# A change to a kernel

A Trainium2 kernel in raw Bass. Each change is traced through the code before it is run; then its result is given, and at the end why.

## The inputs

From the reference program:

~~~python
kernel_name = 'mk_conv_attn_hybrid_d4_conv_nhwc128_c0e06e'
~~~

The reference program's inputs, by name, type and shape:

~~~text
x: float32 [4, 64, 64, 128]
L0_conv_w_qkv: float32 [128, 384]
L0_conv_b_qkv: float32 [384]
L0_conv_w_dw: float32 [384, 1, 3, 3]
L0_conv_b_dw: float32 [384]
L0_conv_pconv_off_w: float32 [4, 32, 32, 3, 3]
L0_conv_w_off: float32 [4, 18, 128]
L0_conv_b_off: float32 [4, 18]
L0_conv_pconv_mask_w: float32 [32, 32, 3, 3]
L0_conv_w_mask: float32 [9, 128]
L0_conv_b_mask: float32 [9]
L0_conv_w_proj: float32 [128, 128]
L0_conv_b_proj: float32 [128]
L1_conv_w_qkv: float32 [128, 384]
L1_conv_w_out: float32 [128, 128]
L1_conv_b_out: float32 [128]
L1_conv_ln_scale: float32 [128]
L2_attn_Wq: float32 [128, 128]
L2_attn_bq: float32 [128]
L2_attn_Wk: float32 [128, 128]
L2_attn_bk: float32 [128]
L2_attn_Wv: float32 [128, 128]
L2_attn_bv: float32 [128]
L2_ffn_gate_w: float32 [64, 128]
L2_ffn_gate_b: float32 [64]
L2_ffn_weight1: float32 [64, 129, 512]
L2_ffn_weight2: float32 [64, 513, 128]
L3_attn_W: float32 [384, 128]
L3_attn_b: float32 [384]
L3_ffn_sigma: float32 [16]
L3_ffn_phi: float32 [4096, 16]
L3_ffn_M_u: float32 [4, 3, 128, 128]
L3_ffn_M_phi_plus: float32 [4, 16, 128, 128]
L3_ffn_M_phi_minus: float32 [4, 16, 128, 128]
L3_ffn_log_weights: float32 [4]
L3_ffn_gumbel: float32 [4]
~~~

## The kernel

This version passes the check below. Parts that the changes do not touch are left out, as marked.

~~~python
from contextlib import ExitStack
import numpy as np
import concourse.bass as bass
from concourse import mybir
F32 = mybir.dt.float32
F32R = mybir.dt.float32r
U32 = mybir.dt.uint32
I32 = mybir.dt.int32
ALU = mybir.AluOpType
ACT = mybir.ActivationFunctionType
AX = mybir.AxisListType.X
P = 128
BATCH, H, W, C = 4, 64, 64, 128
N = H * W
NT = N // P
GROUPS, HC, TAPS = 4, 32, 9
# ... lines 17 to 21 left out
NG = N // 512
OFFS = 2 * GT + TAPS
# ... lines 24 to 27 left out
CH = 64
# ... lines 29 to 31 left out
class Stage:
# ... lines 33 to 45 left out
    def sb(self, name, shape, dt=F32):
        return self.ctx.enter_context(self.nc.sbuf_tensor(f"{self.name}_{name}", shape, dt))
    def psum(self, name, shape):
        return self.ctx.enter_context(self.nc.psum_tensor(f"{self.name}_{name}", shape, F32))
    def sem(self, name):
        self.sems.append(self.nc.alloc_semaphore(f"{self.name}_{name}"))
        return self.sems[-1]
class Chain:
    def __init__(self, eng, sem, gate, base=0):
        self.eng, self.sem, self.gate, self.base, self.n = eng, sem, gate, base, 0
    def __call__(self, instruction):
        self.n += 1
        instruction.then_inc(self.sem, 1)
        hold(self.eng, self.sem, self.base + self.n, self.gate)
# ... lines 60 to 63 left out
def inverse_root(dve, step, root, var, scratch):
    step(dve.reciprocal(root, root))
    step(dve.tensor_tensor(scratch, root, root, ALU.mult))
    step(dve.tensor_tensor(scratch, scratch, var, ALU.mult))
    step(dve.tensor_scalar(scratch, scratch, -0.5, 1.5, ALU.mult, ALU.add))
    step(dve.tensor_tensor(root, root, scratch, ALU.mult))
def token_norm(dve, step, gate, src, dst, stats, mv, ve, root, scratch, eps, s_var, s_std, round_):
    for t in range(NT):
        ins = dve.bn_stats(stats[:, t, :], src[:, t, :])
    step(ins)
    for t in range(NT):
        ins = dve.bn_aggr(mv[:, t, :], stats[:, t, :])
    step(ins)
    step(dve.tensor_scalar(ve, mv[:, :, 1], eps, None, ALU.add))
    dve.sem_inc(s_var, 1)
    hold(dve, s_std, round_, gate)
    inverse_root(dve, step, root, ve, scratch)
    for t in range(NT):
        ins = dve.tensor_scalar(dst[:, t, :], src[:, t, :], mv[:, t, 0:1], root[:, t:t + 1], ALU.subtract, ALU.mult)
    step(ins)
def first_layers(nc, A, x, x_chan, records, meta, mid, mid_chan, out):
    AHEAD = 4
# ... lines 86 to 89 left out
    with ExitStack() as ctx:
        st = Stage(nc, ctx, "l01")
        area = st.sb("area", [P, AREA])
        id_s = st.sb("id", [P, P])
        gm_s = st.sb("gm", [P, P])
        ones = st.sb("ones", [1, P])
# ... lines 96 to 112 left out
        wq_s = st.sb("wq", [P, 3 * C])
# ... lines 114 to 131 left out
        done = [st.sb(f"done{i}", [P, C]) for i in range(2)]
# ... lines 133 to 151 left out
        lst = late[:, 12 * NT:18 * NT].rearrange("p (t k) -> p t k", k=6)
        lmv = late[:, 18 * NT:20 * NT].rearrange("p (t k) -> p t k", k=2)
        lve, lrt, lsc = (late[:, (20 + i) * NT:(21 + i) * NT] for i in range(3))
        NB = 4
        ps = [st.psum(f"ps{i}", [P, 512]) for i in range(NB)]
        ps_s = st.psum("pss", [P, 512])
# ... lines 158 to 173 left out
        diag = rec[:, 2:4, :, :].rearrange("p r k d -> p (r k d)")[:, 2 * N:2 * N + 8 * P].rearrange("p (t c) -> p t c", c=P)
# ... lines 175 to 179 left out
        s_const = st.sem("const")
        s_zero = st.sem("zero")
        s_first = st.sem("first")
# ... lines 183 to 243 left out
        s_gate = st.gates()
# ... lines 245 to 262 left out
        def added(t):
            return (scored(t + 2) if t + 2 < TILES else begun(TILES) + ADDS * (t + 2 - TILES)) + ADDS
        def summed(t):
            return begun(t + 1)
# ... lines 267 to 282 left out
        def taken(jobs, n):
            return sum(1 for j in jobs[:n] if j[0] != "offs")
        def after(jobs, kind, at=NG - 1):
# ... lines 286 to 304 left out
        block = ctx.enter_context(nc.Block())
# ... lines 306 to 476 left out
        def _(pe):
# ... lines 478 to 545 left out
            def linear(b):
                for slot in range(LG):
# ... lines 548 to 561 left out
                    for n, (kind, g, own) in enumerate(lj):
# ... lines 563 to 590 left out
                        if kind == "o":
# ... lines 592 to 594 left out
                            for t in range(4):
                                i = 4 * g + t
                                last = pe.matmul(bank[:, t * P:t * P + P], l_chan[:, i * P:i * P + P], mix, start=True, stop=True)
# ... lines 598 to 614 left out
        def _(act):
# ... lines 616 to 711 left out
            def turned(t):
                act.wait_ge(s_att, t + 1)
                act.activation(att_c[:, :], ps_a, ACT.Copy).then_inc(s_attc, 1)
            def store(t):
                act.wait_ge(s_dve, added(t))
                act.dma_start(mid[t // NT, t % NT * P:t % NT * P + P, :], done[t % 2][:, :]).then_inc(s_done[t % 2], 16)
# ... lines 718 to 739 left out
        def _(dve):
# ... lines 741 to 743 left out
            def moments(values, chain, ready, start, per, stat):
                for g in range(NG):
                    dve.wait_ge(ready, start + per * g)
# ... lines 747 to 752 left out
            def variance(chain, gsum, var, b):
# ... lines 754 to 758 left out
                dve.sem_inc(var, 1)
# ... lines 760 to 778 left out
            def points(b):
                pj = plan(b)
                img = (q_img, k_img, v_img if b else v_img0)
                def finished(f):
                    if f == 0:
                        step_a(margin(0, H))
                    dve.sem_inc(a_dw, 1)
# ... lines 786 to 790 left out
                def shifts(g):
                    n = [j[0:2] for j in pj].index(("offs", g))
                    dve.wait_ge(a_job, jobbed(b) + n + 1)
                    dve.tensor_tensor(off[:, 4 * g:4 * g + 4, :], ps[n % NB][:, :].rearrange("p (t k) -> p t k", k=P)[:, :, 0:OFFS],
                                      bo_s[:, :].unsqueeze(1).broadcast_to([P, 4, OFFS]), ALU.add).then_inc(a_offs, 1)
# ... lines 796 to 804 left out
                def located(part, t0, t1, work, rows, weights):
# ... lines 806 to 809 left out
                    if part == 0:
# ... lines 811 to 813 left out
                        dve.sem_inc(a_point, 1)
# ... lines 815 to 832 left out
                for slot in range(PG):
# ... lines 834 to 837 left out
                    if slot == 4:
                        scaling(step_a, a_std, a_nm, b)
                        dve.tensor_scalar(wn_s[:, :], wq_s[:, :], sc[:, 2:3], None, ALU.mult).then_inc(a_norm, 1)
# ... lines 841 to 846 left out
                    if slot == 5:
                        dve.wait_ge(a_bias, b + 1)
                        dve.tensor_tensor(bn_s[:, :], ps_s[:, 2:5], bq_s[:, :], ALU.add).then_inc(a_norm, 1)
                    if slot == 7 and b == 0:
# ... lines 851 to 865 left out
                        dve.wait_ge(a_act, taken(pj, after(pj, "qt", 0)))
                        for t in range(AHEAD):
                            dve.tensor_copy(row[t][:, GT:QUERY], early_w[:, t, :])
                            step_a(dve.tensor_copy(row[t][:, 0:GT].bitcast(U32), early[6].bitcast(U32)[:, t, :]))
                            dve.sem_inc(s_row[t], 16)
                        filtered_whole(0, q_img, BOTTOM, 3, TAPS)
                        step_a(margin(Y, H))
                        dve.sem_inc(a_dw, 3)
# ... lines 874 to 899 left out
                    if slot == 34:
                        dve.sem_inc(a_meta, 1)
                    yield
            def linear(b):
# ... lines 904 to 907 left out
                for slot in range(LG):
# ... lines 909 to 914 left out
                    if slot == 11:
# ... lines 916 to 918 left out
                        dve.sem_inc(l_kmax, 1)
# ... lines 920 to 922 left out
                    if slot == 20:
                        step_l(dve.tensor_tensor(q, q, hm.unsqueeze(3).broadcast_to(per), ALU.subtract))
                        dve.sem_inc(l_qmax, 1)
                    if slot == 23:
                        dve.wait_ge(l_qexp, b + 1)
                        step_l(dve.tensor_reduce(hs, q, AX, ALU.add))
                        step_l(dve.reciprocal(hsum, hsum))
                        step_l(dve.tensor_scalar(hsum, hsum, float(HC) ** -0.5, None, ALU.mult))
                    if slot == 24:
                        step_l(dve.tensor_tensor(q, q, hs.unsqueeze(3).broadcast_to(per), ALU.mult))
                        dve.sem_inc(l_qdone, 1)
                    if slot == 31:
# ... lines 935 to 940 left out
                        dve.sem_inc(l_blk, 1)
                    if slot == 33:
# ... lines 943 to 945 left out
                        step_l(dve.tensor_scalar(mix, ps_c[:, P:2 * P], ksum[:, :], 1.0 / N, ALU.mult, ALU.mult))
                        dve.scalar_tensor_tensor(mix, bl_s, float(HC) ** 0.5 / 4, mix, ALU.mult, ALU.add).then_inc(l_mixc, 1)
                    if slot == 44:
                        dve.wait_ge(l_act, b * LJ + LJ)
                        for t in range(NT):
                            ins = dve.bn_stats(lst[:, t, :], k_t[:, t, :])
                        step_l(ins)
                    if slot == 45:
                        for t in range(NT):
                            ins = dve.bn_aggr(lmv[:, t, :], lst[:, t, :])
                        step_l(ins)
                        step_l(dve.tensor_scalar(lve, lmv[:, :, 1], 1e-5, None, ALU.add))
                        dve.sem_inc(l_lvar, 1)
                        step_l(dve.tensor_copy(ls_p, ls_s))
                    if slot == 46:
                        dve.wait_ge(l_lstd, b + 1)
                        inverse_root(dve, step_l, lrt, lve, lsc)
                        for t in range(NT):
                            ins = dve.tensor_scalar(fin[:, t, :], k_t[:, t, :], lmv[:, t, 0:1], lrt[:, t:t + 1], ALU.subtract, ALU.mult)
                        step_l(ins)
                        step_l(dve.tensor_tensor(fin, fin, ls_p.unsqueeze(1).broadcast_to([P, NT, C]), ALU.mult))
                        step_l(dve.tensor_tensor(fin, fin, l_tok, ALU.add))
                        dve.sem_inc(l_fin, 1)
                    yield
            def add(t, step):
# ... lines 971 to 979 left out
                step(dve.tensor_tensor(done[t % 2][:, :], ps_p, res[t % 2][:, :], ALU.add))
                step(dve.tensor_tensor(done[t % 2][:, :], done[t % 2][:, :], bo0_s[:, :], ALU.add))
                dve.transpose(turned_t[:, :].rearrange("p (j s) -> p j s", s=HC),
                              done[t % 2][:, :].rearrange("p (j s) -> p j s", s=HC)).then_inc(s_dve, 1)
# ... lines 984 to 986 left out
            for t in range(TILES):
                s, two = t % AHEAD, t % 2
                step = Chain(dve, s_dve, s_gate[2], begun(t))
                held = rec[:, 2 * two:2 * two + 2, :, :].rearrange("p r k d -> p (r k) d")
                view = held.rearrange("p (g k) (c d) -> p g (k c) d", k=TAPS, c=CORNERS)
                asked = ps_q.rearrange("p (g o d) -> p g o d", o=1, d=HC)
                keys, values = view[:, :, :, 0:HC], view[:, :, :, HC:2 * HC]
# ... lines 994 to 997 left out
                for h in range(2):
                    dve.wait_ge(s_rec[2 * two + h], 16 * HT * (t // 2 + 1))
                step(dve.tensor_tensor(keys, keys, asked.broadcast_to([P, GROUPS, TAPS * CORNERS, HC]), ALU.mult))
                step(dve.tensor_reduce(flat, held.rearrange("p k (c d) -> p (k c) d", c=CORNERS)[:, :, 0:HC], AX, ALU.add))
                step(dve.tensor_tensor(flat, flat, wgt, ALU.mult))
                step(dve.tensor_reduce(score[:, :], dots[:, :, :], AX, ALU.add))
                dve.tensor_reduce(low[:, :], score[:, :].rearrange("p (g k) -> p g k", k=TAPS), AX, ALU.min).then_inc(s_dve, 1)
                step.n += 1
                assert step.base + step.n == scored(t)
                if t >= 2:
                    add(t - 2, step)
                    assert step.base + step.n == added(t - 2)
                dve.wait_ge(s_exp, t + 1)
                step(dve.reciprocal(inverse, total[:, :]))
                step(dve.tensor_tensor(share.rearrange("p (g k) -> p g k", k=TAPS), prob[:, :].rearrange("p (g k) -> p g k", k=TAPS),
                                       inverse.unsqueeze(2).broadcast_to([P, GROUPS, TAPS]), ALU.mult))
                step(dve.tensor_tensor(ps_w.rearrange("p (k c) -> p k c", c=CORNERS), wgt.rearrange("p (k c) -> p k c", c=CORNERS),
                                       share.unsqueeze(2).broadcast_to([P, GT, CORNERS]), ALU.mult))
                step(dve.tensor_tensor(values, values, ps_w.rearrange("p (g m) -> p g m", g=GROUPS).unsqueeze(3).broadcast_to(
                    [P, GROUPS, TAPS * CORNERS, HC]), ALU.mult))
                dve.tensor_reduce(att_t[two][:, :].rearrange("p (g d) -> p g d", g=GROUPS),
                                  values.rearrange("p g m d -> p g d m"), AX, ALU.add).then_inc(s_dve, 1)
                step.n += 1
                assert step.base + step.n == summed(t)
                if t < TILES - 1:
                    next(side)
                    next(side)
            step = Chain(dve, s_dve, s_gate[2], begun(TILES))
            for t in (TILES - 2, TILES - 1):
                add(t, step)
                assert step.base + step.n == added(t)
            next(side)
            next(side)
            whole(linear(BATCH - 1))
EXPERTS, HIDDEN = 64, 512
HCH = HIDDEN // P
# ... lines 1034 to 1044 stand in the diff
        wv_s = st.sb("wv", [P, C])
# ... lines 1046 to 1058 stand in the diff
        lst = st.sb("lst", [P, NT, 6])
        lmv = st.sb("lmv", [P, NT, 2])
        lve = st.sb("lve", [P, NT])
        lrt = st.sb("lrt", [P, NT])
        lsc = st.sb("lsc", [P, NT])
        ps = [st.psum(f"ps{i}", [P, 512]) for i in range(6)]
        ps_s = st.psum("pss", [P, 512])
        ps_t = st.psum("pst", [P, 512])
        s_const = st.sem("const")
        s_x = [st.sem(f"x{b}") for b in range(BATCH)]
        s_job = st.sem("job")
        s_act = st.sem("act")
        s_v = st.sem("v")
        s_var = st.sem("var")
        s_std = st.sem("std")
        s_one = st.sem("one")
        s_two = st.sem("two")
        s_diag = st.sem("diag")
        s_scaled = st.sem("scaled")
        s_wkv = st.sem("wkv")
        s_peak = st.sem("peak")
# ... lines 1080 to 1090 stand in the diff
            return [(kind, b, g, "act") for kind in ("u2", "log") for g in range(NG)]
# ... lines 1092 to 1098 stand in the diff
            return sum(j[3] == who for j in jobs[:n + 1])
        ROUND = {key: i + 1 for i, key in enumerate((("one", 0), ("one", 1), ("two", 0), ("one", 2), ("two", 1), ("one", 3), ("two", 2), ("two", 3)))}
        block = ctx.enter_context(nc.Block())
        def tiles(dram, b):
            return dram[bass.ds(b, 1), :, :].rearrange("o (t p) c -> (o p) t c", p=P)
        @block.sync
        def _(sp):
            for dst, src in ((id_s, ident), (wq_s, wq_t), (wk_s, wk), (wv_s, wv), (gw_s, gate_t)):
# ... lines 1107 to 1112 stand in the diff
                for r in (slice(0, P // 2), slice(P // 2, P)):
                    sp.dma_start(toks[r, b, :, :], tiles(x, b)[r, :, :]).then_inc(s_x[b], 16)
            sp.wait_ge(s_pooled, BATCH)
        @block.tensor
        def _(pe):
            pe.wait_ge(s_const, 10 * 16)
            for n, (kind, b, g, _) in enumerate(jobs):
                bank = ps[n % NB]
                if n >= NB:
                    who = jobs[n - NB][3]
                    pe.wait_ge(s_act if who == "act" else s_v, taken(n - NB, who))
                if g == 0:
                    if kind == "u":
# ... lines 1126 to 1147 stand in the diff
                        last = pe.matmul(bank[:, t * P:t * P + P], chan[b % 2][:, i * P:i * P + P], wkv[:, :], start=True, stop=True)
                if kind == "log":
                    e = slice(EXPERTS * (b % 2), EXPERTS * (b % 2) + EXPERTS)
                    last = pe.matmul(bank[e, :], gw_s[:, :], chan[b % 2][:, g * 512:g * 512 + 512], start=True, stop=True)
                if kind == "pt":
                    for t in range(4):
# ... lines 1154 to 1166 stand in the diff
        def _(act):
            act.wait_ge(s_const, 10 * 16)
            def root(k):
                act.wait_ge(s_var, k)
                act.activation(lrt[:, :], lve[:, :], ACT.Sqrt).then_inc(s_std, 1)
            def exponent(pair):
                act.wait_ge(s_peak, pair + 1)
                act.activation(picks[:, pair, :], picks[:, pair, :], ACT.Exp, bias=peak[:, :], accum_out=total[:, :]).then_inc(s_exp, 1)
            root(1)
# ... lines 1176 to 1191 stand in the diff
                act.wait_ge(s_job, n + 1)
                bank = ps[n % NB]
# ... lines 1194 to 1242 stand in the diff
                    dve.wait_ge(s_job, n + 1)
                    t4 = toks[:, b, 4 * g:4 * g + 4, :].rearrange("p t c -> p (t c)")
                    step(dve.tensor_tensor(t4, t4, ps[n % NB][:, :], ALU.add))
                    dve.sem_inc(s_v, 1)
            def chosen(pair):
                logit = picks[:, pair, :]
                dve.wait_ge(s_act, taken(AT["log", 2 * pair + 1, NG - 1], "act"))
# ... lines 1250 to 1258 stand in the diff
                step(dve.tensor_scalar(logit, logit, total[:, :], None, ALU.mult))
                dve.sem_inc(s_pick, 1)
            def summed(pair):
                dve.wait_ge(s_pool, pair * 2 + 2)
# ... lines 1263 to 1291 stand in the diff
        st = Stage(nc, ctx, "l2b")
        QUADS = EXPERTS // 4
        RING = 4
        w1_s = [st.sb(f"w1{i}", [P, 4, HIDDEN]) for i in range(RING)]
        w2_s = [st.sb(f"w2{i}", [P, 4, HCH, C]) for i in range(RING)]
        b1_s = st.sb("b1", [EXPERTS, HIDDEN])
        b2_s = st.sb("b2", [EXPERTS, C])
        pool_s = st.sb("pool", [P, EXPERTS, 32])
        sel = st.sb("sel", [EXPERTS, EXPERTS, 32])
        act_h = [st.sb(f"act_h{i}", [P, HCH, P]) for i in range(2)]
        act_t = [st.sb(f"act_t{i}", [P, HCH, P]) for i in range(2)]
        res_q = st.sb("res_q", [P, QUADS, C])
        res = st.sb("res", [P, BATCH, C])
        id_s = st.sb("id", [P, P])
        ps_h = [st.psum(f"psh{i}", [P, 512]) for i in range(2)]
        ps_t = [st.psum(f"pst{i}", [P, 512]) for i in range(2)]
        ps_o = [st.psum(f"pso{i}", [P, C]) for i in range(2)]
        ps = ps_h + ps_t
        s_const = st.sem("const")
        s_zero = st.sem("zero")
        s_pad = st.sem("pad")
        s_w1 = [st.sem(f"w1{i}") for i in range(RING)]
        s_w2 = [st.sem(f"w2{i}") for i in range(RING)]
        s_h = st.sem("h")
        s_gelu = st.sem("gelu")
        s_t = st.sem("t")
        s_tc = st.sem("tc")
        s_o = st.sem("o")
        s_oc = st.sem("oc")
        s_res = st.sem("res")
        s_job = st.sem("job")
        s_add = st.sem("add")
        s_out = st.sem("out")
        JOBS = NT // 2
        block = ctx.enter_context(nc.Block())
        def tiles(dram, b):
            return dram[b, :, :].rearrange("(t p) c -> p t c", p=P)
        @block.sync
        def _(sp):
            sp.dma_start(id_s[:, :], ident).then_inc(s_const, 16)
# ... lines 1332 to 1349 left out
            for pair in range(BATCH // 2):
                for part in range(4):
                    sp.wait_ge(s_add, pair * JOBS + (part + 1) * JOBS // 4)
                    t = slice(part * NT // 4, part * NT // 4 + NT // 4)
                    for h in range(2):
                        sp.dma_start(tiles(out, 2 * pair + h)[:, t, :], toks[:, 2 * pair + h, t, :]).then_inc(s_out, 16)
            sp.wait_ge(s_out, 16 * 4 * BATCH)
        @block.tensor
        def _(pe):
            pe.wait_ge(s_const, 48)
            pe.wait_ge(s_pad, 3)
            def hidden(q):
# ... lines 1362 to 1367 left out
                for j in range(4):
                    mm = pe.matmul(ps_h[q % 2][32 * j:32 * j + 32, :], pool_s[:, 4 * q + j, :], w1_s[r][:, j, :],
                                   start=False, stop=True, tile_position=(0, 32 * j))
                mm.then_inc(s_h, 1)
            def turn(q):
# ... lines 1373 to 1375 left out
                for k in range(HCH):
                    mm = pe.transpose(ps_t[q % 2][:, k * P:k * P + P], act_h[q % 2][:, k, :], id_s[:, :])
                mm.then_inc(s_t, 1)
            def answer(q):
# ... lines 1380 to 1386 left out
                for k in range(HCH):
                    for j in range(4):
                        mm = pe.matmul(ps_o[q % 2][32 * j:32 * j + 32, :], act_t[q % 2][:, k, 32 * j:32 * j + 32], w2_s[r][:, j, k, :],
                                       start=False, stop=k == HCH - 1, tile_position=(0, 32 * j))
                mm.then_inc(s_o, 1)
# ... lines 1392 to 1399 left out
            for pair in range(BATCH // 2):
                for g in range(JOBS):
# ... lines 1402 to 1404 left out
                    for t in range(2):
                        i = 2 * g + t
                        mm = pe.matmul(ps[n % 4][:, t * 2 * C:t * 2 * C + 2 * C], pick[:, pair, i * P:i * P + P],
                                       res[:, 2 * pair:2 * pair + 2, :].rearrange("p b c -> p (b c)"), start=True, stop=True)
                    mm.then_inc(s_job, 1)
        @block.scalar
        def _(act):
            for q in range(QUADS):
                act.wait_ge(s_h, q + 1)
                if q >= 2:
                    act.wait_ge(s_t, q - 1)
                act.activation(act_h[q % 2][:, :, :].rearrange("p k m -> p m k"), ps_h[q % 2][:, :].rearrange("p (m k) -> p m k", k=HCH),
                               ACT.Gelu).then_inc(s_gelu, 1)
        @block.gpsimd
        def _(pool):
            pool.memset(res[:, :, :], 0.0).then_inc(s_zero, 1)
        @block.vector
        def _(dve):
            dve.memset(pool_s[:, :, :], 0.0).then_inc(s_pad, 1)
            dve.wait_ge(s_pad, 1)
            dve.tensor_copy(pool_s[:, :, 0:BATCH], pooled[:, :, :].rearrange("p b e -> p e b")).then_inc(s_pad, 1)
            dve.wait_ge(s_const, 48)
            dve.tensor_copy(sel[:, :, :], id_s[0:EXPERTS, 0:EXPERTS].unsqueeze(2).broadcast_to([EXPERTS, EXPERTS, 32])).then_inc(s_pad, 1)
            def copy(q):
                dve.wait_ge(s_t, q + 1)
                if q >= 2:
                    dve.wait_ge(s_o, q - 1)
                dve.tensor_copy(act_t[q % 2][:, :, :].rearrange("p k m -> p (k m)"), ps_t[q % 2][:, :]).then_inc(s_tc, 1)
            def keep(q):
                dve.wait_ge(s_o, q + 1)
                dve.tensor_copy(res_q[:, q, :], ps_o[q % 2][:, :]).then_inc(s_oc, 1)
            for q in range(QUADS + 1):
                if q < QUADS:
                    copy(q)
                if q >= 1:
                    keep(q - 1)
            for pair in range(BATCH // 2):
                for g in range(JOBS):
                    n = pair * JOBS + g
                    dve.wait_ge(s_job, n + 1)
                    sums = toks[:, 2 * pair:2 * pair + 2, 2 * g:2 * g + 2, :]
                    dve.tensor_tensor(sums, sums, ps[n % 4][:, :].rearrange("p (t b c) -> p b t c", t=2, b=2), ALU.add).then_inc(s_add, 1)
def choose_candidate(nc, log_weights, gumbel, sigma, m_u, tile_in, chunk_in, wgt, sg, mats_u, tile_mask, chunk_mask):
    with ExitStack() as ctx:
        st = Stage(nc, ctx, "l3c")
# ... lines 1450 to 1463 left out
        s_root = st.sem("root")
# ... lines 1465 to 1467 left out
        block = ctx.enter_context(nc.Block())
        @block.sync
        def _(sp):
            for dst, src in ((z, bcast(log_weights, P)), (gu, bcast(gumbel, P)), (sg, bcast(sigma, P)), (cin, chunk_in)):
                sp.dma_start(dst[:, :], src).then_inc(s_in, 16)
            sp.dma_start(tin[:, :, :], tile_in).then_inc(s_in, 16)
            for i in range(SIZES):
                sp.dma_start(mu[:, i, :, :], m_u[i].rearrange("k d e -> d k e")).then_inc(s_mat[i], 16)
            sp.wait_ge(s_end, 1)
        @block.scalar
        def _(act):
            act.wait_ge(s_z, 1)
            act.activation(soft[:, :], z[:, :], ACT.Exp, bias=peak[:, :], accum_out=total[:, :]).then_inc(s_exp, 1)
            for _ in range(2):
                act.activation(sg[:, :], sg[:, :], ACT.Sqrt).then_inc(s_root, 1)
                act.wait_ge(s_root, _ + 1)
        @block.vector
        def _(dve):
# ... lines 1486 to 1490 left out
            dve.sem_inc(s_z, 1)
# ... lines 1492 to 1514 left out
            dve.sem_inc(s_end, 1)
def causal_attention_layer(nc, x, w_t, b_qk, b_v, causal, ident, tile_mask, mats_u, m_plus, m_minus, wgt, sg, mats, resid, normal, phi, dft_x, phi_hat, x_hat):
    V1 = C + 1
    with ExitStack() as ctx:
        st = Stage(nc, ctx, "l3a")
        toks = [st.sb(f"tok{i}", [P, NT, C]) for i in range(2)]
        chans = [st.sb(f"chan{i}", [P, 2 + N]) for i in range(2)]
        q_c = st.sb("q_c", [P, N])
        k_c = st.sb("k_c", [P, N])
# ... lines 1524 to 1533 left out
        fresh = k_t
        unit = k_c[:, :].rearrange("p (t c) -> p t c", c=C)
        scr = att[:, :, :].rearrange("p t k -> p (t k)")
        part = st.sb("part", [P, 4, C])
        KS = 2
        piece = [st.sb(f"piece{i}", [P, KS, C]) for i in range(2)]
        id_s = st.sb("id", [P, P])
# ... lines 1541 to 1543 left out
        bv_s = st.sb("bv", [P, C])
        den = st.sb("den", [P, NT])
        lst = st.sb("lst", [P, NT, 6])
        lmv = st.sb("lmv", [P, NT, 2])
        lve = st.sb("lve", [P, NT])
        lrt = st.sb("lrt", [P, NT])
        lsc = st.sb("lsc", [P, NT])
        ps = [st.psum(f"ps{i}", [P, 512]) for i in range(8)]
        s_const = st.sem("const")
        s_zero = st.sem("zero")
        s_first = st.sem("first")
        s_piece = [st.sem(f"piece{i}") for i in range(2)]
        s_mixed = st.sem("mixed")
        s_x = [st.sem(f"x{i}") for i in range(2)]
        s_job = st.sem("job")
        s_act = st.sem("act")
        s_v = st.sem("v")
        s_var = st.sem("var")
        s_std = st.sem("std")
        s_one = st.sem("one")
        s_two = st.sem("two")
# ... lines 1565 to 1573 left out
        s_gate = st.gates()
# ... lines 1575 to 1578 left out
        jobs = part_of("u", 0) + part_of("q", 0)
# ... lines 1580 to 1591 left out
        NB = len(ps)
        AT = {(kind, b, g): n for n, (kind, b, g, _) in enumerate(jobs)}
        END = {(kind, b): n for n, (kind, b, g, _) in enumerate(jobs)}
        def taken(n, who):
            return sum(j[3] == who for j in jobs[:n + 1])
        ROUND = {("one", 0): 1}
# ... lines 1598 to 1601 left out
        block = ctx.enter_context(nc.Block())
# ... lines 1603 to 1607 left out
        def _(sp):
            for dst, src in ((id_s, ident), (cs_s, causal), (bqk, b_qk)):
                sp.dma_start(dst[:, :], src).then_inc(s_const, 16)
            sp.dma_start(w_s[:, :, :], w_t.rearrange("c (f d) -> c f d", d=C)).then_inc(s_const, 16)
            sp.dma_start(bv_s[:, :], b_v.broadcast_to([P, C])).then_inc(s_const, 16)
            def load(b):
                for r in HALVES:
                    sp.dma_start(toks[b % 2][r, :, :], tiles(x, b)[r, :, :]).then_inc(s_x[b % 2], 16)
            def pieces(b, two):
                image = normal[b, :, :].rearrange("(c s) d -> c (s d)", s=CH)
                for i in two:
                    n = 1 + 4 * b + i
                    if n >= 2:
                        sp.wait_ge(s_job, AT["f", (n - 3) // 4, (n - 3) % 4 * 4 + 3] + 1 if n > 2 else AT["phi", 0, 1] + 1)
# ... lines 1622 to 1629 left out
            for b in range(BATCH):
                sp.wait_ge(s_two, b + 1)
# ... lines 1632 to 1674 left out
        def _(pe):
            pe.wait_ge(s_const, 5 * 16)
            pe.wait_ge(s_zero, 3)
            for n, (kind, b, g, _) in enumerate(jobs):
                bank = ps[n % NB]
                if n >= NB:
                    who = jobs[n - NB][3]
# ... lines 1682 to 1698 left out
                if kind in ("u", "u2"):
                    for t in range(4):
                        last = pe.transpose(bank[:, t * P:t * P + P], (fresh if kind == "u" else unit)[:, 4 * g + t, :], id_s[:, :])
                if kind in ("q", "k"):
                    last = pe.matmul(bank[:, :], w_s[:, int(kind == "k"), :], chans[b % 2][:, 2 + g * 512:2 + g * 512 + 512], start=True, stop=True)
                if kind == "v":
                    for t in range(4):
                        i = 2 + (4 * g + t) * P
                        last = pe.matmul(bank[:, t * P:t * P + P], chans[b % 2][:, i:i + P], w_s[:, 2, :], start=True, stop=True)
                if kind == "kt":
                    for t in range(4):
                        i = (4 * g + t) * P
                        last = pe.transpose(bank[:, t * P:t * P + P], k_c[:, i:i + P], id_s[:, :])
                if kind == "a":
                    for t in range(4):
                        i = (4 * g + t) * P
                        last = pe.matmul(bank[:, t * P:t * P + P], k_c[:, i:i + P], q_c[:, i:i + P], start=True, stop=True)
                if kind == "s":
                    for t in range(PB * g, min(PB * g + PB, NT - 1)):
                        o = bank[:, (t % PB) * V1:(t % PB) * V1 + V1]
                        last = pe.matmul(o, k_t[:, t, :], v_t[:, t, :], start=True, stop=True)
                if kind == "o":
                    for t in range(PB * g, min(PB * g + PB, NT)):
                        o = bank[:, (t % PB) * V1:(t % PB) * V1 + V1]
                        last = pe.matmul(o, att[:, t, :], v_t[:, t, :], start=True, stop=t == 0)
                        if t:
                            last = pe.matmul(o, q_c[:, t * P:t * P + P], state[:, t, :], start=False, stop=True)
                if kind == "ar":
                    for t in range(4):
                        for lag in range(LAGS):
                            i = 2 + (4 * g + t) * P - lag
                            last = pe.matmul(bank[:, t * P:t * P + P], chans[b % 2][:, i:i + P], mats_u[:, lag, :],
# ... lines 1731 to 1745 left out
            def root(kind, b):
                act.wait_ge(s_var, ROUND[kind, b])
                act.activation(lrt[:, :], lve[:, :], ACT.Sqrt).then_inc(s_std, 1)
# ... lines 1749 to 1809 left out
            def one(b):
                dve.wait_ge(s_x[b % 2], 32 * (b // 2 + 1))
                token_norm(dve, step, s_gate[3], toks[b % 2], fresh, lst, lmv, lve[:, :], lrt[:, :], lsc[:, :], 1e-5, s_var, s_std, ROUND["one", b])
                dve.sem_inc(s_one, 1)
            def two(b):
                token_norm(dve, step, s_gate[3], toks[b % 2], unit, lst, lmv, lve[:, :], lrt[:, :], lsc[:, :], 1e-5, s_var, s_std, ROUND["two", b])
                dve.sem_inc(s_two, 1)
# ... lines 1817 to 1826 left out
            def values(b):
                for g in range(NG):
                    n = AT["v", b, g]
                    dve.wait_ge(s_job, n + 1)
                    step(dve.tensor_tensor(v_t[:, 4 * g:4 * g + 4, 0:C], ps[n % NB][:, :].rearrange("p (t c) -> p t c", c=C),
                                           bv_s[:, :].unsqueeze(1).broadcast_to([P, 4, C]), ALU.add))
                    dve.sem_inc(s_v, 1)
# ... lines 1834 to 1889 left out
        st = Stage(nc, ctx, "l3p")
# ... lines 1891 to 1905 left out
        id_s = st.sb("id", [P, P])
        lag = st.sb("lag", [P, 8, FILTERS])
        ps = [st.psum(f"ps{i}", [P, 2, 512]) for i in range(3)]
        ps_y = st.psum("psy", [P, 4, C])
        ps_m = st.psum("psm", [P, 512])
        s_const = st.sem("const")
# ... lines 1912 to 1933 left out
        s_gate = st.gates()
# ... lines 1935 to 1937 left out
        block = ctx.enter_context(nc.Block())
# ... lines 1939 to 2008 left out
        def _(pool):
            gate = s_gate[1]
            pool.memset(own[:, :, :, :], 0.0).then_inc(s_zero, 1)
            pool.wait_ge(s_mat, 2)
            pool.memset(xs[1], 0.0).then_inc(s_zero, 1)
            pool.wait_ge(s_const, CONSTS)
            pool.wait_ge(s_zero, 2)
            def body(t):
                if t.has(2):
                    if t.has(0):
                        hold(pool, s_psi, t.n + 1, gate)
                    f = four[t.side(2)][:, :, :]
                    pool.tensor_copy(f, fil[:, t.row(2), :].broadcast_to([P, 8, FILTERS])).then_inc(s_four, 1)
                    hold(pool, s_four, 2 * t.n + 5, gate)
                    pool.tensor_tensor(f, f, lag[:, :, :], ALU.mult).then_inc(s_four, 1)
            turns(pool, body)
# ... lines 2025 to 2189 left out
        st = Stage(nc, ctx, "l3r")
# ... lines 2191 to 2198 left out
        ps = [st.psum(f"ps{i}", [P, 512]) for i in range(8)]
        s_const = st.sem("const")
        s_in = [st.sem(f"in{i}") for i in range(RING)]
        s_job = st.sem("job")
        s_add = st.sem("add")
        s_out = [st.sem(f"out{i}") for i in range(RING)]
        block = ctx.enter_context(nc.Block())
# ... lines 2206 to 2211 left out
        def _(sp):
            sp.dma_start(dy[:, :], dft_y).then_inc(s_const, 16)
            for n in range(JOBS):
                pair, cols = at(n)
                r = n % RING
                if n >= RING:
                    sp.wait_ge(s_out[r], 16)
                for h in range(2):
                    image = y_hat[2 * pair + h:2 * pair + h + 1, :, :, :, :].rearrange("b a w s d -> (b a w) (s d)")
                    sp.dma_start(yin[r][h][:, :], image[:, cols]).then_inc(s_in[r], 16)
                sp.dma_start(tok[r][:, :], chunks(resid, pair)[:, cols]).then_inc(s_in[r], 16)
        @block.tensor
        def _(pe):
            pe.wait_ge(s_const, 16)
            for n in range(JOBS):
                r = n % RING
                pe.wait_ge(s_in[r], 48 * (n // RING + 1))
                for g in range(NX):
                    m = n * NX + g
                    if m >= 8:
                        pe.wait_ge(s_add, m - 7)
                    for h in range(2):
                        mm = pe.matmul(ps[m % 8][CH * h:CH * h + CH, :], dy[:, :], yin[r][h][:, g * 512:g * 512 + 512], start=True, stop=True)
                    mm.then_inc(s_job, 1)
        @block.vector
        def _(dve):
            for m in range(JOBS * NX):
                dve.wait_ge(s_job, m + 1)
                t = tok[m // NX % RING][:, m % NX * 512:m % NX * 512 + 512]
                dve.scalar_tensor_tensor(t, ps[m % 8][:, :], chunk_mask[:, :], t, ALU.mult, ALU.add).then_inc(s_add, 1)
        @block.scalar
        def _(act):
            for n in range(JOBS):
                pair, cols = at(n)
                act.wait_ge(s_add, (n + 1) * NX)
                act.dma_start(chunks(out, pair)[:, cols], tok[n % RING][:, :]).then_inc(s_out[n % RING], 16)
            for r in range(RING):
                act.wait_ge(s_out[r], 16 * (1 + int(r + RING < JOBS)))
# ... lines 2250 to 2265 left out
    zero, one = np.zeros(CH + 1), np.ones(CH + 1)
# ... lines 2267 to 2279 left out
    first, last = slice(0, CH // 2), slice(CH // 2, CH)
# ... lines 2281 to 2323 left out
        st = Stage(nc, ctx, "l2")
        pooled = st.sb("pooled", [P, BATCH, EXPERTS])
        toks = st.sb("toks", [P, BATCH, NT, C])
        picks = st.sb("picks", [P, BATCH // 2, N])
# ... lines 2328 to 2340 left out
    normal = nc.dram_tensor("l3_normal", (BATCH, N, C), F32).ap()
# ... lines 2342 to 2346 left out
        st = Stage(nc, ctx, "l3")
# ... lines 2348 to 2377 left out
~~~

## The check

Each version is built for the chip and then run in the instruction-level simulator with its race detector on. The run must end, and the outputs must be finite and agree with the reference within bounds. A version can fail by a data race, a semaphore race, a deadlock, NaN or inf, wrong values, a read of memory that it has not written, or a refusal by the build. The simulator fills memory that was never written with NaN and refuses most reads of bytes that still belong to an earlier tile. The race detector takes semaphore waits and drains, with what follows from them, as order. Queue order serves between TensorE's matmuls and transposes, except in the row-tile case below; on another engine it does not order a compute instruction's write after an earlier compute instruction's read, whatever the distance. It also counts as data races, when nothing orders them, two engines on one PSUM bank and 32-partition quadrant, reads included; two matmuls from different row tiles of one tiling mode into one bank and quadrant; and two Pool instructions in which different Q7 cores both read or both write the same 16 partitions, the cores being counted from each operand's start partition. A wait on an engine's compute instruction covers its earlier compute instructions. Most reads of SBUF or PSUM bytes last written under another tensor's name are refused, padding included.

## Change 1, to the kernel above

~~~diff
--- before.py
+++ after.py
@@ -1034,11 +1034,11 @@
 def gate_layer(nc, x, wq_t, wk, wv, bq, bk, bv, gate_t, gate_b, ident, toks, picks, pooled):
     with ExitStack() as ctx:
         st = Stage(nc, ctx, "l2a")
-        fresh = st.sb("fresh", [P, NT, C])
-        unit = st.sb("unit", [P, 2, NT, C])
+        fresh = st.sb("fresh", [P, NT, C + 1])
+        unit = st.sb("unit", [P, 3, NT, C])
         chan = [st.sb(f"chan{i}", [P, N]) for i in range(2)]
-        k_c = st.sb("k_c", [P, N])
-        rest = fresh[:, :, :].rearrange("p t c -> p (t c)")
+        rest = fresh[:, :, :].rearrange("p t c -> p (t c)")[:, 0:N]
+        UNIT = (0, 1, 2, 0)
         id_s = st.sb("id", [P, P])
         wq_s = st.sb("wq", [P, C])
         wk_s = st.sb("wk", [P, C])
@@ -1046,13 +1046,18 @@
         b3_s = st.sb("b3", [P, 3])
         gw_s = st.sb("gw", [P, EXPERTS])
         gb_s = st.sb("gb", [P, 1])
-        part = st.sb("part", [P, NG])
+        gram = st.sb("gram", [P, C + 1])
+        half = st.sb("half", [P, C])
+        prod = st.sb("prod", [P, C])
+        cross = st.sb("cross", [P, C])
+        rows = st.sb("rows", [P, 2, C])
+        ones = st.sb("ones", [P, 1])
+        both = st.sb("both", [P, 1])
         kv = st.sb("kv", [P, 1])
         bkv = st.sb("bkv", [P, 1])
         diag = st.sb("diag", [P, P])
         wkv = st.sb("wkv", [P, C])
         rep = st.sb("rep", [P, P])
-        scr = st.sb("scr", [P, 512])
         top = st.sb("top", [P, 8])
         peak = st.sb("peak", [P, 1])
         total = st.sb("total", [P, 1])
@@ -1080,11 +1085,21 @@
         s_exp = st.sem("exp")
         s_pick = st.sem("pick")
         s_pool = st.sem("pool")
+        s_rows = st.sem("rows")
+        s_fixed = st.sem("fixed")
+        s_gram = st.sem("gram")
+        s_half = st.sem("half")
+        s_halfc = st.sem("halfc")
+        s_prod = st.sem("prod")
+        s_sum = st.sem("sum")
+        s_kv = st.sem("kv")
+        s_folded = st.sem("folded")
+        s_pl = st.sem("pl")
         s_pooled = st.sem("pooled")
         s_dve = st.sem("dve")
         s_gate = st.gates()
         def first(b):
-            return [(kind, b, g, who) for kind, who in (("u", "act"), ("k", "act"), ("v", "dve")) for g in range(NG)]
+            return [("u", b, g, "act") for g in range(NG)] + [("gram", b, 0, "act")]
         def mixed(b):
             return [("o", b, g, "dve") for g in range(NG)]
         def gated(b):
@@ -1092,7 +1107,7 @@
         def turned(pair):
             return [("pt", pair, g, "act") for g in range(NG)]
         jobs = first(0) + mixed(0) + first(1) + gated(0) + mixed(1) + first(2) + gated(1) + mixed(2)
-        jobs += first(3) + turned(0) + gated(2) + mixed(3) + gated(3) + turned(1)
+        jobs += first(3) + gated(2) + mixed(3) + turned(0) + gated(3) + turned(1)
         NB = len(ps)
         AT = {(kind, b, g): n for n, (kind, b, g, _) in enumerate(jobs)}
         def taken(n, who):
@@ -1107,6 +1122,8 @@
                 sp.dma_start(dst[:, :], src).then_inc(s_const, 16)
             for i, src in enumerate((bq, bk, bv)):
                 sp.dma_start(b3_s[:, i:i + 1], src).then_inc(s_const, 16)
+            for i, src in enumerate((bk, bv)):
+                sp.dma_start(rows[:, i, :], src.rearrange("d o -> o d").broadcast_to([P, C])).then_inc(s_rows, 16)
             for h in range(2):
                 sp.dma_start(gb_s[EXPERTS * h:EXPERTS * h + EXPERTS, :], gate_b).then_inc(s_const, 16)
             for b in range(BATCH):
@@ -1126,22 +1143,19 @@
                         pe.wait_ge(s_one, b + 1)
                     if kind == "u2":
                         pe.wait_ge(s_two, b + 1)
-                    if kind in ("k", "log"):
+                    if kind == "log":
                         pe.wait_ge(s_act, taken(n - 1, "act"))
                     if kind == "o":
-                        pe.wait_ge(s_diag, b + 1)
-                        pe.matmul(ps_s[:, 0:P], wq_s[:, :], diag[:, :], start=True, stop=True)
-                        pe.matmul(ps_s[:, P:2 * P], rep[:, :], id_s[:, :], start=True, stop=True).then_inc(s_scaled, 1)
                         pe.wait_ge(s_wkv, b + 1)
                     if kind == "pt":
                         pe.wait_ge(s_pick, b + 1)
                 if kind in ("u", "u2"):
                     for t in range(4):
-                        src = fresh[:, 4 * g + t, :] if kind == "u" else unit[:, b % 2, 4 * g + t, :]
+                        src = fresh[:, 4 * g + t, 0:C] if kind == "u" else unit[:, UNIT[b], 4 * g + t, :]
                         last = pe.transpose(bank[:, t * P:t * P + P], src, id_s[:, :])
-                if kind in ("k", "v"):
-                    w = wk_s if kind == "k" else wv_s
-                    last = pe.matmul(bank[:, :], w[:, :], chan[b % 2][:, g * 512:g * 512 + 512], start=True, stop=True)
+                if kind == "gram":
+                    for t in range(NT):
+                        last = pe.matmul(bank[:, 0:C + 1], fresh[:, t, 0:C], fresh[:, t, :], start=t == 0, stop=t == NT - 1)
                 if kind == "o":
                     for t in range(4):
                         i = 4 * g + t
@@ -1154,13 +1168,23 @@
                         i = 4 * g + t
                         last = pe.transpose(bank[:, t * P:t * P + P], picks[:, b, i * P:i * P + P], id_s[:, :])
                 last.then_inc(s_job, 1)
+                if kind == "gram":
+                    pe.wait_ge(s_gram, b + 1)
+                    if b:
+                        pe.wait_ge(s_folded, b)
+                    pe.matmul(ps_s[:, 2 * P:3 * P], gram[:, 0:C], wk_s[:, :], start=True, stop=True).then_inc(s_half, 1)
+                    pe.wait_ge(s_prod, b + 1)
+                    pe.matmul(ps_s[:, 3 * P:3 * P + 1], prod[:, :], ones[:, :], start=True, stop=True).then_inc(s_sum, 1)
+                    pe.wait_ge(s_diag, b + 1)
+                    pe.matmul(ps_s[:, 0:P], wq_s[:, :], diag[:, :], start=True, stop=True)
+                    pe.matmul(ps_s[:, P:2 * P], rep[:, :], id_s[:, :], start=True, stop=True).then_inc(s_scaled, 1)
                 if kind == "pt" and g == NG - 1:
                     pe.wait_ge(s_act, taken(n, "act"))
                     if b:
                         pe.wait_ge(s_pooled, 2)
                     for h in range(2):
                         for t in range(NT):
-                            mm = pe.matmul(ps_t[:, 64 * h:64 * h + 64], unit[:, h, t, :], rest[:, t * P + 64 * h:t * P + 64 * h + 64],
+                            mm = pe.matmul(ps_t[:, 64 * h:64 * h + 64], unit[:, UNIT[2 * b + h], t, :], rest[:, t * P + 64 * h:t * P + 64 * h + 64],
                                            start=t == 0, stop=t == NT - 1)
                         mm.then_inc(s_pool, 1)
         @block.scalar
@@ -1176,16 +1200,12 @@
             for n, (kind, b, g, who) in enumerate(jobs):
                 if who != "act":
                     continue
-                if g == 0 and kind == "k" and b in (1, 2):
-                    root(ROUND["two", b - 1])
-                if g == 0 and kind == "k" and b == 3:
+                if g == 0 and kind == "u2":
+                    root(ROUND["two", b])
+                if g == 0 and kind == "log" and b < 2:
+                    root(ROUND["one", b + 2])
+                if g == 0 and kind == "log" and b == 2:
                     exponent(0)
-                if g == 0 and kind == "k" and b:
-                    act.wait_ge(s_v, taken(AT["v", b - 1, NG - 1], "dve"))
-                if g == 0 and kind == "log" and b == 0:
-                    root(ROUND["one", 2])
-                if g == 0 and kind == "u2" and b >= 2:
-                    root(ROUND["two", b])
                 if g == 0 and kind == "pt" and b:
                     act.wait_ge(s_pool, 2)
                     exponent(b)
@@ -1194,49 +1214,81 @@
                 cols = slice(g * 512, g * 512 + 512)
                 if kind in ("u", "u2"):
                     ins = act.activation(chan[b % 2][:, cols], bank[:, :], ACT.Copy)
-                if kind == "k":
-                    ins = act.activation(k_c[:, cols], bank[:, :], ACT.Identity, bias=b3_s[:, 1:2])
+                if kind == "gram":
+                    act.activation(gram[:, :], bank[:, 0:C + 1], ACT.Copy).then_inc(s_gram, 1)
+                    act.wait_ge(s_half, b + 1)
+                    act.activation(half[:, :], ps_s[:, 2 * P:3 * P], ACT.Copy).then_inc(s_halfc, 1)
+                    if b == 0:
+                        root(ROUND["one", 1])
+                    act.wait_ge(s_fixed, 2)
+                    act.wait_ge(s_sum, b + 1)
+                    act.activation(kv[:, :], ps_s[:, 3 * P:3 * P + 1], ACT.Identity, bias=both[:, :]).then_inc(s_kv, 1)
+                    act.wait_ge(s_scaled, b + 1)
+                    ins = act.activation(wkv[:, :], ps_s[:, 0:P], ACT.Copy)
+                    ins.then_inc(s_wkv, 1)
+                    act.wait_ge(s_wkv, b + 1)
+                    act.sem_inc(s_act, 1)
+                    continue
                 if kind == "log":
                     e = slice(EXPERTS * (b % 2), EXPERTS * (b % 2) + EXPERTS)
                     ins = act.activation(picks[e, b // 2, cols], bank[e, :], ACT.Identity, bias=gb_s[e, :])
                 if kind == "pt":
                     ins = act.activation(rest[:, cols], bank[:, :], ACT.Copy)
                 ins.then_inc(s_act, 1)
-                if g == NG - 1 and kind == "k" and b == 0:
-                    root(ROUND["one", 1])
-                if g == NG - 1 and kind == "log" and b == 1:
-                    root(ROUND["one", 3])
+        @block.gpsimd
+        def _(pool):
+            pool.memset(ones[:, :], 1.0).then_inc(s_fixed, 1)
+            pool.wait_ge(s_const, 10 * 16)
+            pool.wait_ge(s_rows, 32)
+            step = Chain(pool, s_pl, s_gate[1])
+            step(pool.tensor_tensor(both[:, :], b3_s[:, 1:2], b3_s[:, 2:3], ALU.mult))
+            pool.tensor_scalar(both[:, :], both[:, :], float(N), None, ALU.mult).then_inc(s_fixed, 1)
+            step(pool.tensor_tensor(rows[:, 0, :], rows[:, 0, :], wv_s[:, :], ALU.mult))
+            step(pool.tensor_tensor(rows[:, 1, :], rows[:, 1, :], wk_s[:, :], ALU.mult))
+            step(pool.tensor_tensor(cross[:, :], rows[:, 0, :], rows[:, 1, :], ALU.add))
+            for b in range(BATCH):
+                pool.wait_ge(s_gram, b + 1)
+                step(pool.tensor_scalar(prod[:, :], cross[:, :], gram[:, C:C + 1], None, ALU.mult))
+                pool.wait_ge(s_halfc, b + 1)
+                step(pool.tensor_tensor(half[:, :], half[:, :], wv_s[:, :], ALU.mult))
+                step(pool.tensor_tensor(prod[:, :], prod[:, :], half[:, :], ALU.add))
+                pool.sem_inc(s_prod, 1)
+                pool.wait_ge(s_kv, b + 1)
+                step(pool.tensor_scalar(diag[:, :], id_s[:, :], kv[:, :], None, ALU.mult))
+                step(pool.tensor_tensor(bkv[:, :], kv[:, :], b3_s[:, 0:1], ALU.mult))
+                step(pool.tensor_copy(rep[:, :], bkv[:, :].broadcast_to([P, P])))
+                pool.sem_inc(s_diag, 1)
         @block.vector
         def _(dve):
             dve.wait_ge(s_const, 10 * 16)
             step = Chain(dve, s_dve, s_gate[3])
-            def normal(b, src, dst, kind, done):
-                token_norm(dve, step, s_gate[3], src, dst, lst, lmv, lve[:, :], lrt[:, :], lsc[:, :], 1e-5, s_var, s_std, ROUND[kind, b])
+            def normal(b, dst, kind, ready, value, done):
+                src = toks[:, b, :, :]
+                for t in range(NT):
+                    ins = dve.bn_stats(lst[:, t, :], src[:, t, :])
+                step(ins)
+                for t in range(NT):
+                    ins = dve.bn_aggr(lmv[:, t, :], lst[:, t, :])
+                step(ins)
+                step(dve.tensor_scalar(lve[:, :], lmv[:, :, 1], 1e-5, None, ALU.add))
+                dve.sem_inc(s_var, 1)
+                dve.wait_ge(s_std, ROUND[kind, b])
+                inverse_root(dve, step, lrt[:, :], lve[:, :], lsc[:, :])
+                if value:
+                    dve.wait_ge(ready, value)
+                for t in range(NT):
+                    ins = dve.tensor_scalar(dst[:, t, 0:C], src[:, t, :], lmv[:, t, 0:1], lrt[:, t:t + 1], ALU.subtract, ALU.mult)
+                step(ins)
                 dve.sem_inc(done, 1)
             def one(b):
                 dve.wait_ge(s_x[b], 32)
-                normal(b, toks[:, b, :, :], fresh[:, :, :], "one", s_one)
+                normal(b, fresh, "one", s_job, AT["gram", b - 1, 0] + 1 if b else 0, s_one)
             def two(b):
-                if b == 2:
-                    dve.wait_ge(s_pool, 2)
-                normal(b, toks[:, b, :, :], unit[:, b % 2, :, :], "two", s_two)
-            def values(b):
-                for g in range(NG):
-                    n = AT["v", b, g]
-                    dve.wait_ge(s_act, taken(n, "act"))
-                    dve.wait_ge(s_job, n + 1)
-                    step(dve.scalar_tensor_tensor(scr[:, :], ps[n % NB][:, :], b3_s[:, 2:3], k_c[:, g * 512:g * 512 + 512],
-                                                  ALU.add, ALU.mult, accum_out=part[:, g:g + 1]))
-                    dve.sem_inc(s_v, 1)
-                step(dve.tensor_reduce(kv[:, :], part[:, :], AX, ALU.add))
-                step(dve.tensor_scalar(diag[:, :], id_s[:, :], kv[:, :], None, ALU.mult))
-                step(dve.tensor_tensor(bkv[:, :], kv[:, :], b3_s[:, 0:1], ALU.mult))
-                step(dve.tensor_copy(rep[:, :], bkv[:, :].broadcast_to([P, P])))
-                dve.sem_inc(s_diag, 1)
+                normal(b, unit[:, UNIT[b], :, :], "two", s_pool, 2 if b == 3 else 0, s_two)
             def folded(b):
-                dve.wait_ge(s_scaled, b + 1)
-                dve.tensor_copy(wkv[:, :], ps_s[:, 0:P]).then_inc(s_wkv, 1)
+                dve.wait_ge(s_wkv, b + 1)
                 step(dve.tensor_tensor(toks[:, b, :, :], toks[:, b, :, :], ps_s[:, P:2 * P].unsqueeze(1).broadcast_to([P, NT, C]), ALU.add))
+                dve.sem_inc(s_folded, 1)
             def added(b):
                 for g in range(NG):
                     n = AT["o", b, g]
@@ -1250,9 +1302,11 @@
                 step(dve.tensor_reduce(peak[:, :], logit, AX, ALU.max))
                 step(dve.tensor_scalar(peak[:, :], peak[:, :], -1.0, None, ALU.mult))
                 dve.sem_inc(s_peak, 1)
+            def answered(pair):
+                logit = picks[:, pair, :]
                 dve.wait_ge(s_exp, pair + 1)
                 step(dve.max(top[:, :], logit))
-                dve.wait_ge(s_job, AT["u", 3, NG - 1] + 1)
+                dve.wait_ge(s_job, AT["gram", 3, 0] + 1)
                 step(dve.match_replace(rest, top[:, :], logit, 0.0))
                 step(dve.reciprocal(total[:, :], total[:, :]))
                 step(dve.tensor_tensor(logit, logit, rest, ALU.subtract))
@@ -1263,29 +1317,24 @@
                 for h in range(2):
                     step(dve.tensor_copy(pooled[:, 2 * pair + h, :], ps_t[:, 64 * h:64 * h + 64]))
                     dve.sem_inc(s_pooled, 1)
+            dve.memset(fresh[:, :, C], 1.0).then_inc(s_fixed, 1)
+            dve.wait_ge(s_fixed, 3)
             one(0)
-            values(0)
-            folded(0)
             one(1)
-            added(0)
-            two(0)
-            values(1)
-            one(2)
-            folded(1)
-            added(1)
-            two(1)
-            values(2)
-            one(3)
-            folded(2)
-            added(2)
-            chosen(0)
-            values(3)
-            summed(0)
-            two(2)
-            folded(3)
-            added(3)
-            two(3)
+            for b in range(BATCH):
+                folded(b)
+                if b == 3:
+                    answered(0)
+                added(b)
+                two(b)
+                if b + 2 < BATCH:
+                    one(b + 2)
+                if b == 2:
+                    chosen(0)
+                if b == 3:
+                    summed(0)
             chosen(1)
+            answered(1)
             summed(1)
 def expert_layer(nc, toks, pick, pooled, w1, b1, w2, b2, ident, out):
     with ExitStack() as ctx:
~~~

### Trace

1. Diff in order.
 - Buffers: `fresh` gets rows of C+1, `unit` three slots with `UNIT = (0, 1, 2, 0)`. `k_c`, `scr` and `part` go. `gram`, `half`, `prod`, `cross`, `rows`, `ones` and `both` come.
 - Ten semaphores are added. `first(b)` becomes 8 "u" jobs plus one "gram". `turned(0)` moves behind `mixed(3)`.
 - SP: two broadcast DMAs into `rows`, on `s_rows`.
 - PE: gram accumulates in one ring bank; four small matmuls go to `ps_s`.
 - ACT: roots and exponents move; the gram branch writes `gram`, `half`, `kv`, `wkv`.
 - Pool: a new block. DVE: `values` goes, `normal` is inlined, `chosen` is split, the order becomes a loop.

2. Algebra. Before, kv[d] = sum over n of (k+bk)(v+bv). Now the gram job gives G = X·Xᵀ in columns 0:C and the token sum s in column C, from the ones column. `half` = Gᵀ·wk with G symmetric, and `half*wv` summed over partitions by `prod.T @ ones` gives the quadratic term. `cross` = bk·wv + bv·wk, times s[c] from `gram[:, C:C+1]`, gives the linear terms. `both` = N·bk·bv enters as bias. The expansion is complete. `rows` index 0 holds bk and meets `wv_s`; index 1 holds bv and meets `wk_s`: the right crossing.

3. Job numbers with NG = 8, NB = 6: first0 0-8, mixed0 9-16, first1 17-25, gated0 26-41, mixed1 42-49, first2 50-58, gated1 59-74, mixed2 75-82, first3 83-91, gated2 92-107, mixed3 108-115, turned0 116-123, gated3 124-139, turned1 140-147. Gram's 129 fp32 columns fit one 2 KiB bank, with `start` only at t = 0 and no other group open there.

4. Can `act.wait_ge(s_fixed, 2)` be met by different increments? The three come from Pool's `ones`, Pool's `both` and DVE's column memset. One Pool and the DVE increment would reach 2 before `both` exists. But ACT arrives only after `s_job` 9; PE got there after `s_one` 1, and DVE gives that after `dve.wait_ge(s_fixed, 3)`. All three increments precede the wait. The read of `both` is also behind `s_sum`, hence `s_prod`, hence Pool's earlier writes.

5. `ps_s` conflicts, b = 1. PE waits `s_gram` 2 and `s_folded` 1, writes 2P:3P; ACT reads after `s_half` and raises `s_halfc`. PE writes column 3P only after `s_prod`, which Pool gives after `s_halfc`. ACT reads it, raising `s_kv`; PE writes 0:2P only after `s_diag`, which follows `s_kv`. ACT reads 0:P after `s_scaled`; DVE reads P:2P after `s_wkv`, so not beside ACT. The next round's first write stands behind `s_folded`. Every pair on the bank is chained.

6. Reuse of single buffers.
 - `gram` at round b: PE's last read is behind `s_half`, Pool's behind `s_prod` and `s_sum`, both already waited by ACT.
 - `half` likewise.
 - `prod` rewritten by Pool: PE's read finished before `s_kv` of the previous round.
 - `kv`: Pool's readers precede `s_diag`, then `s_scaled`. `diag` and `rep`: PE's reads precede `s_scaled`, which ACT waited before the next `s_gram`.
 - `wkv`: overwritten after `s_scaled` b+1, and PE issued that after `mixed(b-1)`: o(0) at 9-16 against gram(1) at 25, o(2) at 75-82 against gram(3) at 91.
 Pool operands all start at partition 0 and stay in SBUF; `step` separates dependent Pool instructions, and the chain's next link covers the unchained `both` scaling, which touches only `both`.

7. `chan`: u2(0) writes chan[0] at 26 after o(0); o(1) reads chan[1] at 42-49, filled at 17-24 and untouched by gated0. u(2) writes chan[0] at 50, log(0) ended at 41. u2(2) at 92 follows o(2); o(3) reads chan[1] at 108-115, before u2(3) at 124. ACT's own `s_job` waits cover these reads.

8. `fresh`, `rest`. one(b) rewrites only 0:C after gram(b-1), which follows all u(b-1) transposes. `match_replace(rest, ...)` destroys the ones column; it waits `AT["gram", 3, 0] + 1` = 92, the last use of the column. `rest` is 4096 of 4128 elements under the same tensor. For pair 1, DVE has passed `s_pool` 2 in two(3), and ACT waits `s_pool` 2 before its pt writes.

9. `unit`: pair 0 reads slots 0 and 1, pair 1 slots 2 and 0. two(3) rewrites slot 0 behind `s_pool` 2, raised by pair 0's two final matmuls.

10. Roots. DVE runs one0, one1, two0, one2, two1, one3, two2, two3, exactly `ROUND` 1-8. ACT: root 1 first, 2 in gram(0), 3 at job 26, 4 at 34, 5 at 59, 6 at 67, 7 at 92, 8 at 124. In gram(0), root 2 needs only one(1)'s statistics, and `s_halfc` is already raised, so Pool is not stopped.

11. Deadlock at the tight places. gram(1) needs folded(0), before two(0). one(2) needs root 4 at job 34; u2(0) has `s_two` 1 already. one(3) needs root 6 at 67; gram(2) before it needs folded(1), already issued. gram(3) needs folded(2), right after one(3). exponent(0) at job 100 needs chosen(0), after two(2), whose root 7 is at 92. folded(3) needs gram(3) only. answered(0) needs `s_exp` 1 and precedes added(3), so pt(0) at 116 gets `s_pick`. two(3) needs root 8, which ACT reaches after pt(0), and `s_pool` 2 from PE after the same jobs. Then chosen(1), exponent(1) at 140, answered(1), summed(1). No cycle.

12. `peak`, `total`: chosen(1) rewrites `peak` after DVE waited `s_exp` 1; exponent(1) rewrites `total` after `s_peak` 2, later than answered(0)'s use. `s_v` now counts only "o" jobs, as `taken(..., "dve")` does. `act.sem_inc(s_act, 1)` follows a wait on `s_wkv`, which covers the bank read and the earlier increments.

13. Space: toks 65536, picks 32768, pooled 1024, fresh 16512, unit 49152, chan 32768, small tiles about 8400: about 206160 bytes against the about 208 KiB that the Trainium skill's SBUF page gives as usable. The growth is 1132 bytes. Some code around this stage is left out, but no further allocation is shown.

14. Weighing: no fault was met. The riskiest new access is ACT's read of `both` behind a three-source semaphore, closed by `dve.wait_ge(s_fixed, 3)` before `one(0)` together with `act.wait_ge(s_sum, b + 1)`. Rounding through the gram form stays fp32 and should be within bounds; a changed pick is a small remainder of risk. The forecast is a pass.

Verdict before the run: it passes the check (chance of passing: 85 in 100).

### Result

The version passed the check. It also gave the right result on a Trainium2 chip.

## Why change 1 passed

A near version failed with a data race:

~~~text
PsumBankConflict: PSUM bank conflict (core 0): DVE READ(l2a_pss) and the earlier Activation READ(l2a_pss) both use PSUM bank 6, partitions 0-31, and nothing orders them: the earlier instruction is Activation instruction #1833 and engine DVE is only synchronized with Activation instructions through #1832.
Prior Instruction I-15887 : ACT Activation wait:S[l2a_scaled]>=1 out=[dt.float32@l2a_wkv_set:[[128, 128], [1, 128]]] in=[dt.float32@l2a_pss_set:[[512, 128], [1, 128]], 0, 1, 0] func=ActivationFunctionType.Copy  update:S[l2a_wkv]++1
[cut]
~~~

From that version to this one:

~~~diff
--- before.py
+++ after.py
@@ -1171,10 +1171,10 @@
                 if kind == "gram":
                     pe.wait_ge(s_gram, b + 1)
+                    if b:
+                        pe.wait_ge(s_folded, b)
                     pe.matmul(ps_s[:, 2 * P:3 * P], gram[:, 0:C], wk_s[:, :], start=True, stop=True).then_inc(s_half, 1)
                     pe.wait_ge(s_prod, b + 1)
                     pe.matmul(ps_s[:, 3 * P:3 * P + 1], prod[:, :], ones[:, :], start=True, stop=True).then_inc(s_sum, 1)
                     pe.wait_ge(s_diag, b + 1)
-                    if b:
-                        pe.wait_ge(s_folded, b)
                     pe.matmul(ps_s[:, 0:P], wq_s[:, :], diag[:, :], start=True, stop=True)
                     pe.matmul(ps_s[:, P:2 * P], rep[:, :], id_s[:, :], start=True, stop=True).then_inc(s_scaled, 1)
@@ -1287,5 +1287,5 @@
                 normal(b, unit[:, UNIT[b], :, :], "two", s_pool, 2 if b == 3 else 0, s_two)
             def folded(b):
-                dve.wait_ge(s_scaled, b + 1)
+                dve.wait_ge(s_wkv, b + 1)
                 step(dve.tensor_tensor(toks[:, b, :, :], toks[:, b, :, :], ps_s[:, P:2 * P].unsqueeze(1).broadcast_to([P, NT, C]), ALU.add))
                 dve.sem_inc(s_folded, 1)
~~~

The change divides the readers of `ps_s` between two engines. ACT copies `ps_s[:, 0:P]` into `wkv`, while DVE in `folded` reads `ps_s[:, P:2 * P]`. The columns are disjoint, but the bank and partitions are the same. The check's rule counts two engines on one bank and quadrant as a race, reads included, and the Trainium skill's PSUM page reports the same collision measured on the chip.

The line that holds this is `dve.wait_ge(s_wkv, b + 1)`: ACT's copy raises `s_wkv`, so DVE starts after that read. The near version waited on `s_scaled`, which PE raises for both readers at once. Its message names exactly this pair: DVE READ(l2a_pss) against I-15887, the ACT copy with output `l2a_wkv`, in bank 6.

The other differing lines concern the bank's next round. PE now waits `s_folded` before the `half` matmul writes `ps_s[:, 2 * P:3 * P]`. In the near version that wait came only before the `diag` matmul, but PE's ring waits on `s_v` before the gram job already stood behind DVE's earlier `folded` read. The printed message names no pair of the next round, and neither line was run alone.

Within a round, `s_half`, `s_halfc`, `s_prod`, `s_sum`, `s_kv`, `s_diag` and `s_scaled` chain the remaining uses.

The trace in hindsight. Step 5 decided it: it put DVE's read behind `s_wkv` and the next round's first PE write behind `s_folded`, the two places where the near version differs. Step 14 ranked `both` as the riskiest access instead, though the near version broke on `ps_s`. Recounted: the jobs run 0 to 147, `AT["gram", 3, 0] + 1` is 92, and the growth is 1132 bytes. The result settles the doubts of steps 13 and 14: space, with some code around the stage left out, and rounding through the gram form, which stayed within the check's bounds. The chip run separately gave the right result.

To carry over. When a change hands one of two reads of a PSUM bank to another engine, check that the two readers are ordered with each other, even on disjoint columns, and that the next round's first write to the bank waits for the last reader.
